# A change to a kernel

A Trainium2 kernel in Tile. Each change is traced through the code before it is run; then its result is given, and at the end why.

## The inputs

From the reference program:

~~~python
kernel_name = 'mk_macaron_d2_jaxref_r8_d034b1'
~~~

The reference program's inputs, by name, type and shape:

~~~text
L0_attn_x: float32 [8, 256, 128]
L0_attn_Wqkv: float32 [384, 128]
L0_attn_Wproj: float32 [128, 128]
L0_attn_bproj: float32 [128]
L0_ffn_norm_g: float32 [128]
L0_ffn_norm_b: float32 [128]
L0_ffn_slot_g: float32 [128]
L0_ffn_slot_b: float32 [128]
L0_ffn_scale: float32 [1]
L0_ffn_slot_embeds: float32 [16, 64, 128]
L0_ffn_Wg: float32 [16, 128, 256]
L0_ffn_bg: float32 [16, 256]
L0_ffn_Wu: float32 [16, 128, 256]
L0_ffn_bu: float32 [16, 256]
L0_ffn_Wd: float32 [16, 256, 128]
L0_ffn_bd: float32 [16, 128]
L1_attn_Wq: float32 [128, 128]
L1_attn_Wk: float32 [128, 128]
L1_attn_Wv: float32 [128, 128]
L1_attn_Wo: float32 [128, 128]
L1_attn_bo: float32 [128]
L1_attn_proj: float32 [16, 32, 8]
L1_ffn_w1_w: float32 [512, 128]
L1_ffn_w1_s: float32 [512]
L1_ffn_w2_w: float32 [512, 128]
L1_ffn_w2_s: float32 [512]
L1_ffn_h1_w: float32 [512, 512]
L1_ffn_h1_s: float32 [512]
L1_ffn_h2_w: float32 [512, 512]
L1_ffn_h2_s: float32 [512]
L1_ffn_w3_w: float32 [128, 512]
L1_ffn_w3_s: float32 [128]
~~~

## The kernel

This version passes the check below. Lines that stand in the diff are not repeated here, as marked.

~~~python
from contextlib import ExitStack
import concourse.bass as bass
import concourse.tile as tile
from concourse import mybir
from concourse.bass import ts
from concourse.masks import make_identity
from concourse._compat import with_exitstack
F32 = mybir.dt.float32
AF = mybir.ActivationFunctionType
ALU = mybir.AluOpType
AX = mybir.AxisListType
P = 128
@with_exitstack
# ... lines 14 to 49 stand in the diff
        if turn[0] % 2:
            nc.vector.tensor_copy(dst, src)
        else:
            nc.scalar.copy(dst, src)
    def load(name, shape, src=None, eng=nc.sync):
# ... lines 55 to 85 stand in the diff
    w1 = load("w1T", [P, NH])
    w2w = load("w2T", [P, NH])
    s1 = load("s1", [P, NO])
# ... lines 89 to 97 stand in the diff
    wv = load("WvT", [P, D])
    wo = load("WoT", [P, D])
    bo = load("bo", [P, D], i["bo"].partition_broadcast(P))
    proj = load("projT", [P, M])
    ident = const.tile([P, P], F32, tag="ident", name="ident")
    make_identity(nc, ident)
    def block_mask(n, value, name):
        w = P // n
        t = const.tile([P, n], F32, tag=name, name=name)
        nc.gpsimd.memset(t, value)
        nc.gpsimd.affine_select(
            out=t, in_=t, compare_op=ALU.is_ge, fill=0.0, base=0,
            pattern=[[-w, n]], channel_multiplier=1,
        )
        nc.gpsimd.affine_select(
            out=t, in_=t, compare_op=ALU.is_ge, fill=0.0, base=w - 1,
            pattern=[[w, n]], channel_multiplier=-1,
        )
        return t
    m16 = block_mask(H, 1.0, "m16")
# ... lines 118 to 164 stand in the diff
        proj.unsqueeze(1).to_broadcast([P, H, M]),
# ... lines 166 to 175 stand in the diff
            got = front(n)
            if before is not None:
# ... lines 178 to 521 stand in the diff
    from concourse.bass_utils import run_bass_kernel_spmd
    def get(name):
        return np.asarray(inputs[name])
    def columns(a):
# ... lines 526 to 540 stand in the diff
        **{k + "T": get("L1_attn_" + k).T for k in ("Wq", "Wk", "Wv", "Wo")},
        "bo": get("L1_attn_bo"),
        "projT": get("L1_attn_proj").transpose(0, 2, 1).reshape(P, -1),
        **{k + "T": get(f"L1_ffn_{k}_w").T for k in ("w1", "w2", "h1", "h2", "w3")},
        "s1": columns(get("L1_ffn_w1_s")),
        "s2": columns(get("L1_ffn_w2_s")),
        "hs1": columns(get("L1_ffn_h1_s")),
        "hs2": columns(get("L1_ffn_h2_s")),
        "s3": get("L1_ffn_w3_s"),
    }
    nc = bacc.Bacc("TRN2", target_bir_lowering=False, num_devices=1)
    arrays, aps = {}, {}
    for name, a in laid.items():
        a = np.ascontiguousarray(a)
        arrays[f"in_{name}"] = a
        aps[name] = nc.dram_tensor(
            f"in_{name}", a.shape, mybir.dt.from_np(a.dtype), kind="ExternalInput"
        ).ap()
    out = nc.dram_tensor("out_0", (8, 256, 128), F32, kind="ExternalOutput").ap()
    with tile.TileContext(nc) as tc:
        macaron_kernel(tc, aps, out)
    return run_bass_kernel_spmd(nc, [arrays], core_ids=[0]).results[0]["out_0"]
~~~

## The check

Each version is built for the chip and then run in the instruction-level simulator with its race detector on. The run must end, and the outputs must be finite and agree with the reference within bounds. A version can fail by a data race, a semaphore race, a deadlock, NaN or inf, wrong values, a read of memory that it has not written, or a refusal by the build. The simulator fills memory that was never written with NaN and refuses most reads of bytes that still belong to an earlier tile. Tile gives a tile its slot at its first write; tiles of one tag take their slots in the order in which the code first writes them, while other ready work may be reordered; a deadlock over slots is found when the kernel is built.

## Change 1, to the kernel above

~~~diff
--- before.py
+++ after.py
@@ -14,36 +14,38 @@
 def macaron_kernel(ctx: ExitStack, tc: tile.TileContext, i: dict, out: bass.AP):
     nc = tc.nc
     B, N, D = out.shape
-    G, BG = 2, 4
     TT = N // P
-    NT = BG * TT
+    NT = B * TT
     E, S, F = 16, 64, 256
     NS = E * S
     NJ = NS // P
     H, DK, M = 16, 8, 32
     NH = 512
     NO = NH // P
+    S1 = S + 1
+    NB = B // 2
     const = ctx.enter_context(tc.tile_pool(name="const", bufs=1))
-    xp = ctx.enter_context(tc.tile_pool(name="xp", bufs=1))
-    yp = ctx.enter_context(tc.tile_pool(name="yp", bufs=2))
+    yp = ctx.enter_context(tc.tile_pool(name="yp", bufs=5))
     ytp = ctx.enter_context(tc.tile_pool(name="ytp", bufs=3))
     b16 = ctx.enter_context(tc.tile_pool(name="b16", bufs=1))
-    b8 = ctx.enter_context(tc.tile_pool(name="b8", bufs=4))
-    w4 = ctx.enter_context(tc.tile_pool(name="w4", bufs=7))
-    w2 = ctx.enter_context(tc.tile_pool(name="w2", bufs=4))
+    b8 = ctx.enter_context(tc.tile_pool(name="b8", bufs=8))
+    w4 = ctx.enter_context(tc.tile_pool(name="w4", bufs=4))
+    wep = ctx.enter_context(tc.tile_pool(name="wep", bufs=3))
     sm = ctx.enter_context(tc.tile_pool(name="sm", bufs=4))
     psa = ctx.enter_context(tc.tile_pool(name="psa", bufs=3, space=bass.MemoryType.PSUM))
     psb = ctx.enter_context(tc.tile_pool(name="psb", bufs=2, space=bass.MemoryType.PSUM))
-    def pa(shape):
-        return psa.tile(shape, F32, tag="a", name="pa")
-    def pb(shape):
-        return psb.tile(shape, F32, tag="b", name="pb")
-    def t4(shape):
-        return w4.tile(shape, F32, tag="w4", name="t4")
-    def t2(shape):
-        return w2.tile(shape, F32, tag="w2", name="t2")
-    def t8(shape):
-        return b8.tile(shape, F32, tag="b8", name="t8")
+    def pa(shape, name="pa"):
+        return psa.tile(shape, F32, tag="a", name=name)
+    def pb(shape, name="pb"):
+        return psb.tile(shape, F32, tag="b", name=name)
+    def t4(shape, name="t4"):
+        return w4.tile(shape, F32, tag="w4", name=name)
+    def t4b(shape, name):
+        return w4.tile(shape, F32, tag="w4b", name=name, bufs=2)
+    def t8(shape, name="t8"):
+        return b8.tile(shape, F32, tag="b8", name=name)
+    def small(shape, name, bufs=None):
+        return sm.tile(shape, F32, tag=name, name=name, bufs=bufs)
     turn = [0]
     def evacuate(dst, src):
         turn[0] += 1
@@ -55,31 +57,23 @@
         t = const.tile(shape, F32, tag=name, name=name)
         eng.dma_start(t, i[name] if src is None else src)
         return t
-    xs = [xp.tile([P, NT, D], F32, tag=f"x{g}", name=f"x{g}") for g in range(G)]
+    x = const.tile([P, NT, D], F32, tag="x", name="x")
     xin = i["L0_attn_x"].rearrange("b (p t) d -> p b t d", t=TT)
     xout = out.rearrange("b (p t) d -> p b t d", t=TT)
-    def x_of(g):
-        return xs[g].rearrange("p (b t) d -> p b t d", t=TT)
-    nc.sync.dma_start(x_of(0), xin[:, 0:BG])
-    se_raw = t4([P, NJ, D])
+    def x_of(b, n=1):
+        return x[:, b * TT : (b + n) * TT, :].rearrange("p (b t) d -> p b t d", t=TT)
+    for q in range(4):
+        nc.sync.dma_start(x_of(2 * q, 2), xin[:, 2 * q : 2 * q + 2])
+    se_raw = t4([P, NJ, D], "se_raw")
     nc.scalar.dma_start(se_raw, i["slot_embeds"].rearrange("(j p) d -> p j d", p=P))
-    ng = load("norm_g", [P, 1])
-    nb = load("norm_b", [P, 1])
-    sg = load("slot_g", [P, 1])
-    sb = load("slot_b", [P, 1])
-    sc = load("scale", [P, 1], i["scale"].partition_broadcast(P))
-    nc.sync.dma_start(x_of(1), xin[:, BG : 2 * BG])
-    wg = const.tile([P, E, F], F32, tag="wg", name="wg")
-    wu = const.tile([P, E, F], F32, tag="wu", name="wu")
-    wd = const.tile([P, E, 2, D], F32, tag="wd", name="wd")
-    bg = load("bg", [P, E, 2], eng=nc.scalar)
-    bu = load("bu", [P, E, 2], eng=nc.scalar)
-    bd = load("bd", [P, E], eng=nc.scalar)
-    for q in range(4):
-        e4 = slice(4 * q, 4 * q + 4)
-        nc.sync.dma_start(wg[:, e4, :], i["Wg"][e4].rearrange("e d f -> d e f"))
-        nc.gpsimd.dma_start(wu[:, e4, :], i["Wu"][e4].rearrange("e d f -> d e f"))
-        nc.sync.dma_start(wd[:, e4], i["Wd"][e4].rearrange("e (c p) o -> p e c o", p=P))
+    sg = load("slot_g", [P, 1], eng=nc.scalar)
+    sb = load("slot_b", [P, 1], eng=nc.scalar)
+    sc = load("scale", [P, 1], i["scale"].partition_broadcast(P), eng=nc.scalar)
+    ng = load("norm_g", [P, 1], eng=nc.scalar)
+    nb = load("norm_b", [P, 1], eng=nc.scalar)
+    bg = load("bg", [P, E, 2], eng=nc.gpsimd)
+    bu = load("bu", [P, E, 2], eng=nc.gpsimd)
+    bd = load("bd", [P, E, D], i["bd"].partition_broadcast(P), eng=nc.gpsimd)
     wqkv = load("WqkvT", [P, 3 * D])
     wproj = load("WprojT", [P, D])
     bproj = load("bproj", [P, D], i["bproj"].partition_broadcast(P))
@@ -89,9 +83,7 @@
     s2 = load("s2", [P, NO])
     hs1 = load("hs1", [P, NO])
     hs2 = load("hs2", [P, NO])
-    h1w = load("h1T", [P, NO, NH], i["h1T"].rearrange("(k p) o -> p k o", p=P))
-    h2w = load("h2T", [P, NO, NH], i["h2T"].rearrange("(k p) o -> p k o", p=P))
-    w3 = load("w3T", [P, NO, D], i["w3T"].rearrange("(k p) o -> p k o", p=P))
+    w3s = load("w3T", [P, NO, D], i["w3T"].rearrange("(k p) o -> p k o", p=P))
     s3 = load("s3", [P, D], i["s3"].partition_broadcast(P))
     wq = load("WqT", [P, D])
     wk = load("WkT", [P, D])
@@ -118,47 +110,52 @@
     half16 = block_mask(H, 0.5, "half16")
     m4 = block_mask(4, 1.0, "m4")
     EPS = 1e-5
-    eps = const.tile([P, 1], F32, tag="eps", name="eps")
-    nc.gpsimd.memset(eps, EPS)
-    eps2 = const.tile([P, 1], F32, tag="eps2", name="eps2")
-    nc.gpsimd.memset(eps2, EPS * EPS)
-    def normalize(y, x, twice):
-        mv = sm.tile([P, NT, 2], F32, tag="mv", name="mv")
-        for t in range(NT):
-            st = sm.tile([P, 6], F32, tag="st", name="st")
+    power = const.tile([P, NJ], F32, tag="power", name="power")
+    nc.gpsimd.memset(power, -0.5)
+    def normalize(y, x, n, twice):
+        mv = small([P, n, 2], "mv")
+        for t in range(n):
+            st = small([P, 6], "st")
             nc.vector.bn_stats(st, x[:, t, :])
             nc.vector.bn_aggr(mv[:, t, :], st)
-        sd = sm.tile([P, NT], F32, tag="sd", name="sd")
-        if twice:
-            nc.scalar.activation(sd, mv[:, :, 1], AF.Sqrt, bias=eps2, scale=1.0 + EPS)
-        else:
-            nc.scalar.activation(sd, mv[:, :, 1], AF.Sqrt, bias=eps, scale=1.0)
-        rs = sm.tile([P, NT], F32, tag="rs", name="rs")
-        nc.vector.reciprocal(rs, sd)
-        for t in range(NT):
-            nc.vector.tensor_scalar(
+        rs = small([P, n], "rs")
+        nc.gpsimd.tensor_scalar(
+            rs, mv[:, :, 1], 1.0 + EPS if twice else 1.0, EPS * EPS if twice else EPS,
+            ALU.mult, ALU.add,
+        )
+        nc.gpsimd.tensor_tensor(rs, rs, power[:, 0:n], ALU.pow)
+        for t in range(n):
+            nc.gpsimd.tensor_scalar(
                 y[:, t, :], x[:, t, :], mv[:, t, 0:1], rs[:, t : t + 1], ALU.subtract, ALU.mult
             )
-    def transposed(y, half, finish):
-        pt = pb([P, 4, P])
-        for t in range(4):
-            nc.tensor.transpose(pt[:, t, :], y[:, 4 * half + t, :], ident)
-        yt = ytp.tile([P, 512], F32, tag="yt", name="yt")
+    def norm(tiles, twice):
+        n = len(tiles)
+        y = yp.tile([P, n, D], F32, tag="y", name="y")
+        normalize(y, x[:, tiles[0] : tiles[0] + n, :], n, twice)
+        return y
+    def transposed(y, n, finish):
+        pt = pb([P, n, P], "pty")
+        for t in range(n):
+            nc.tensor.transpose(pt[:, t, :], y[:, t, :], ident)
+        yt = ytp.tile([P, n * P], F32, tag="yt", name="yt")
         finish(yt, pt.rearrange("p t c -> p (t c)"))
         return yt
     gs = const.tile([P, 1], F32, tag="gs", name="gs")
     bs = const.tile([P, 1], F32, tag="bs", name="bs")
     nc.vector.tensor_mul(gs, sg, sc)
     nc.vector.tensor_mul(bs, sb, sc)
-    se_n = t4([P, NJ, D])
-    normalize(se_n, se_raw, False)
-    seT = const.tile([P, NS], F32, tag="seT", name="seT")
-    pse = pa([P, NJ, P])
+    se_n = t4([P, NJ, D], "se_n")
+    normalize(se_n, se_raw, NJ, False)
+    seT = [const.tile([P, NJ, 2, S], F32, tag=f"seT{k}", name=f"seT{k}") for k in range(2)]
+    pse = pa([P, NJ, P], "pse")
     for j in range(NJ):
         nc.tensor.transpose(pse[:, j, :], se_n[:, j, :], ident)
     nc.vector.tensor_scalar(
-        seT, pse.rearrange("p j c -> p (j c)"), gs, bs, ALU.mult, ALU.add
+        seT[0].rearrange("p j k s -> p (j k s)"), pse.rearrange("p j c -> p (j c)"),
+        gs, bs, ALU.mult, ALU.add,
     )
+    for k in range(2):
+        nc.gpsimd.tensor_copy(seT[1][:, :, k, :], seT[0][:, :, 1 - k, :])
     pbd = const.tile([P, H, M], F32, tag="pbd", name="pbd")
     nc.gpsimd.tensor_tensor(
         pbd,
@@ -166,10 +163,8 @@
         m16.unsqueeze(2).to_broadcast([P, H, M]),
         ALU.mult,
     )
-    s3h = const.tile([P, D], F32, tag="s3h", name="s3h")
-    nc.gpsimd.tensor_scalar(s3h, s3, 0.5, None, ALU.mult)
-    w3s = const.tile([P, NO, D], F32, tag="w3s", name="w3s")
-    nc.gpsimd.tensor_tensor(w3s, w3, s3h.unsqueeze(1).to_broadcast([P, NO, D]), ALU.mult)
+    nc.gpsimd.tensor_scalar(s3, s3, 0.5, None, ALU.mult)
+    nc.gpsimd.tensor_tensor(w3s, w3s, s3.unsqueeze(1).to_broadcast([P, NO, D]), ALU.mult)
     def pipelined(items, front, back):
         before = None
         for n in items:
@@ -178,344 +173,361 @@
                 back(*before)
             before = (n, got)
         back(*before)
-    def moe(g, y):
-        x = xs[g]
+    def dispatch(b, y, slots):
         def affine(dst, src):
             nc.vector.tensor_scalar(dst, src, ng, nb, ALU.mult, ALU.add)
-        yt = [transposed(y, half, affine) for half in range(2)]
-        slots = b16.tile([P, NJ, BG, 2, S], F32, tag="slots", name="slots")
-        comb = [t8([P, NJ, N]) for _ in range(BG)]
-        rsum = sm.tile([P, NT], F32, tag="rsum", name="rsum", bufs=2)
-        ssum = sm.tile([P, NT], F32, tag="ssum", name="ssum", bufs=2)
-        def keys(b):
-            return yt[b // 2][:, (b % 2) * N : (b % 2 + 1) * N]
-        def combine_front(b, t):
-            pl = pa([P, NS])
-            for h in range(2):
-                nc.tensor.matmul(
-                    pl[:, ts(h, 512)], keys(b)[:, ts(t, P)], seT[:, ts(h, 512)],
-                    start=True, stop=True,
-                )
-            mx = sm.tile([P, 1], F32, tag="mx", name="mx")
+        yt = transposed(y, TT, affine)
+        se = seT[b % 2].rearrange("p j k s -> p j (k s)")
+        comb = t8([P, NJ, N], "comb")
+        for h in range(2):
+            pl = pa([P, 4, N], "pl")
+            for j in range(4):
+                nc.tensor.matmul(pl[:, j, :], se[:, 4 * h + j, :], yt, start=True, stop=True)
+            raw = comb[:, 4 * h : 4 * h + 4, :]
+            nc.scalar.copy(raw, pl)
+            mx = small([P, 4], "mx")
             nc.vector.tensor_reduce(mx, pl, AX.X, ALU.max, negate=True)
-            ex = t4([P, NS])
-            n = b * TT + t
-            nc.scalar.activation(ex, pl, AF.Exp, bias=mx, accum_out=ssum[:, n : n + 1])
-            return ex
-        def combine_back(b, t, ex):
-            pt = pa([P, NJ, P])
-            for j in range(NJ):
-                nc.tensor.transpose(pt[:, j, :], ex[:, ts(j, P)], ident)
-            for h in range(2):
-                evacuate(comb[b][:, ts(h, 4), ts(t, P)], pt[:, ts(h, 4), :])
-        def dispatch_front(b, h):
-            pl = pa([P, 4, N])
-            for j in range(4):
-                nc.tensor.matmul(
-                    pl[:, j, :], seT[:, ts(4 * h + j, P)], keys(b), start=True, stop=True
-                )
-            mx = sm.tile([P, 4], F32, tag="mx4", name="mx4")
-            nc.vector.tensor_reduce(mx, pl, AX.X, ALU.max, negate=True)
-            ex = t4([P, 4, N])
-            su = sm.tile([P, 4], F32, tag="su4", name="su4")
+            ex = t4([P, 4, N], "ex")
+            su = small([P, 4], "su")
             for j in range(4):
                 nc.scalar.activation(
-                    ex[:, j, :], pl[:, j, :], AF.Exp,
+                    ex[:, j, :], raw[:, j, :], AF.Exp,
                     bias=mx[:, j : j + 1], accum_out=su[:, j : j + 1],
                 )
-            rs = sm.tile([P, 4], F32, tag="rs4", name="rs4")
+            rs = small([P, 4], "rsu")
             nc.vector.reciprocal(rs, su)
             nc.gpsimd.tensor_tensor(ex, ex, rs.unsqueeze(2).to_broadcast([P, 4, N]), ALU.mult)
-            return ex
-        def dispatch_back(b, h, ex):
-            pt = pa([P, TT, 4, P])
+            pt = pa([P, TT, 4, P], "pt")
+            dm = t4b([P, TT, 4 * P], "dm")
             for t in range(TT):
                 for j in range(4):
                     nc.tensor.transpose(pt[:, t, j, :], ex[:, j, ts(t, P)], ident)
-            dm = t4([P, TT, 4 * P])
+                evacuate(dm[:, t, :], pt[:, t].rearrange("p j c -> p (j c)"))
+            po = pb([P, 4, 2, S], "pos")
             for t in range(TT):
-                evacuate(dm[:, t, :], pt[:, t].rearrange("p j c -> p (j c)"))
-            po = pb([P, 4, P])
-            for t in range(TT):
-                nc.tensor.matmul(
-                    po.rearrange("p j s -> p (j s)"), y[:, b * TT + t, :], dm[:, t, :],
+                nc.tensor.matmul(
+                    po.rearrange("p j k s -> p (j k s)"), y[:, t, :], dm[:, t, :],
                     start=(t == 0), stop=(t == TT - 1),
                 )
+            blocks = slice(1, 3) if b % 2 else slice(0, 4, 3)
             nc.vector.tensor_scalar(
-                slots[:, 4 * h : 4 * h + 4, b].rearrange("p j k s -> p j (k s)"), po, ng, nb,
-                ALU.mult, ALU.add,
-            )
-        steps = []
-        for b in range(BG):
-            for k in range(2):
-                steps += [(dispatch_front, dispatch_back, b, k), (combine_front, combine_back, b, k)]
-        pipelined(steps, lambda s: s[0](*s[2:]), lambda s, ex: s[1](*s[2:], ex))
-        nc.vector.reciprocal(rsum, ssum)
-        nc.vector.tensor_scalar_mul(rsum, rsum, 0.5)
-        def expert_front(e):
-            pe = pa([P, 2, 2, BG * S])
-            rhs = slots[:, e // 2, :, e % 2, :]
-            for k, w in enumerate((wg, wu)):
+                slots[:, 4 * h : 4 * h + 4, b // 2, blocks, 0:S], po, ng, nb, ALU.mult, ALU.add
+            )
+        pm = small([P, N], "pm", bufs=2)
+        nc.vector.tensor_reduce(pm, comb.rearrange("p j n -> p n j"), AX.X, ALU.max)
+        pt = pb([P, TT, P], "ptm")
+        for t in range(TT):
+            nc.tensor.transpose(pt[:, t, :], pm[:, ts(t, P)], ident)
+        mn = small([P, TT], "mn")
+        nc.vector.tensor_reduce(mn, pt, AX.X, ALU.max)
+        pbc = pb([P, N], "pbc")
+        for t in range(TT):
+            nc.tensor.matmul(
+                pbc[:, ts(t, P)], mn[:, t : t + 1].to_broadcast([P, P]), ident,
+                start=True, stop=True,
+            )
+        mb = small([P, N], "mb", bufs=2)
+        nc.scalar.copy(mb, pbc)
+        for h in range(2):
+            raw = comb[:, 4 * h : 4 * h + 4, :]
+            nc.gpsimd.tensor_tensor(
+                raw, raw, mb.unsqueeze(1).to_broadcast([P, 4, N]), ALU.subtract
+            )
+            nc.scalar.activation(raw, raw, AF.Exp)
+        return comb
+    def experts(slots):
+        eo = slots.rearrange("p j a k s -> p j (a k s)").rearrange(
+            "p j (b n) -> p j b n", n=2 * S1
+        )
+        def front(e):
+            we = wep.tile([P, 6 * P], F32, tag="we", name="we")
+            nc.sync.dma_start(we, i["We"][e])
+            rhs = slots[:, e // 2, :, e % 2 :: 2, 0:S]
+            ht = t4([P, 2, B * S], "ht")
+            for c in range(2):
+                pe = pa([P, 2, B * S], "pe")
+                for k in range(2):
+                    nc.tensor.matmul(
+                        pe[:, k, :], we[:, ts(2 * k + c, P)], rhs, start=True, stop=True
+                    )
+                ga = w4.tile([P, B * S], F32, tag="ga", name="ga", bufs=3)
+                nc.scalar.activation(ga, pe[:, 0, :], AF.Gelu, bias=bg[:, e, c : c + 1])
+                nc.vector.scalar_tensor_tensor(
+                    ht[:, c, :], pe[:, 1, :], bu[:, e, c : c + 1], ga, ALU.add, ALU.mult
+                )
+            return we, ht
+        def back(e, got):
+            we, ht = got
+            j, k = e // 2, e % 2
+            po = pb([P, NB, P], "poe")
+            for q in range(NB):
                 for c in range(2):
                     nc.tensor.matmul(
-                        pe[:, k, c, :], w[:, e, ts(c, P)], rhs, start=True, stop=True
+                        po[:, q, :], ht[:, c, ts(q, P)], we[:, ts(4 + c, P)],
+                        start=(c == 0), stop=(c == 1),
                     )
-            ga = t2([P, 2, BG * S])
-            ht = t2([P, 2, BG * S])
-            for c in range(2):
-                nc.scalar.activation(ga[:, c, :], pe[:, 0, c, :], AF.Gelu, bias=bg[:, e, c : c + 1])
-                nc.vector.scalar_tensor_tensor(
-                    ht[:, c, :], pe[:, 1, c, :], bu[:, e, c : c + 1], ga[:, c, :], ALU.add, ALU.mult
-                )
-            return ht
-        def expert_back(e, ht):
-            po = pb([P, BG * S])
-            for c in range(2):
-                nc.tensor.matmul(po, wd[:, e, c, :], ht[:, c, :], start=(c == 0), stop=(c == 1))
-            nc.vector.tensor_scalar(
-                slots[:, e // 2, :, e % 2, :], po.rearrange("p (b s) -> p b s", b=BG),
-                bd[:, e : e + 1], None, ALU.add,
-            )
-        pipelined(range(E), expert_front, expert_back)
-        def out_front(b):
-            pt = pa([P, NJ, P])
+            for u in range(2):
+                rows = slice(u * S, (u + 1) * S)
+                nc.vector.tensor_tensor(
+                    eo[rows, j, (u ^ k) :: 2, 0:D], po[rows],
+                    bd[rows, e, :].unsqueeze(1).to_broadcast([S, NB, D]), ALU.add,
+                )
+            if k:
+                nc.gpsimd.memset(eo[:, j, :, D : D + 1], 2.0)
+        pipelined(range(E), front, back)
+        return eo
+    def combine(b, comb, eo):
+        po = pb([P, TT, 256], "poc")
+        for t in range(TT):
             for j in range(NJ):
-                nc.tensor.transpose(
-                    pt[:, j, :], slots[:, j, b].rearrange("p k s -> p (k s)"), ident
-                )
-            eo = t4([P, NJ, D])
-            for h in range(2):
-                evacuate(eo[:, ts(h, 4), :], pt[:, ts(h, 4), :])
-            return eo
-        def out_back(b, eo):
-            for t in range(TT):
-                n = b * TT + t
-                po = pb([P, D])
-                for j in range(NJ):
-                    nc.tensor.matmul(
-                        po, comb[b][:, j, ts(t, P)], eo[:, j, :],
-                        start=(j == 0), stop=(j == NJ - 1),
-                    )
-                nc.vector.scalar_tensor_tensor(
-                    x[:, n, :], po, rsum[:, n : n + 1], x[:, n, :], ALU.mult, ALU.add
-                )
-        pipelined(range(BG), out_front, out_back)
-    def plus_bias(x, bias):
-        nc.gpsimd.tensor_tensor(x, x, bias.unsqueeze(1).to_broadcast([P, NT, D]), ALU.add)
-    def project(x, b, ot, w):
-        po = pb([P, TT, D])
+                nc.tensor.matmul(
+                    po[:, t, 0 : D + 1], comb[:, j, ts(t, P)], eo[:, j, b, 0 : D + 1],
+                    start=(j == 0), stop=(j == NJ - 1),
+                )
+        rc = small([P, TT], "rc")
+        nc.vector.reciprocal(rc, po[:, :, D])
+        for t in range(TT):
+            n = b * TT + t
+            nc.vector.scalar_tensor_tensor(
+                x[:, n, :], po[:, t, 0:D], rc[:, t : t + 1], x[:, n, :], ALU.mult, ALU.add
+            )
+    def tiles(b, n=1):
+        return list(range(b * TT, (b + n) * TT))
+    def plus_bias(b, bias):
+        xb = x[:, ts(b, TT), :]
+        nc.gpsimd.tensor_tensor(xb, xb, bias.unsqueeze(1).to_broadcast([P, TT, D]), ALU.add)
+    def project(b, ot, w):
+        po = pb([P, TT, D], "pop")
         for t in range(TT):
             nc.tensor.matmul(po[:, t, :], ot[:, ts(t, P)], w, start=True, stop=True)
         xb = x[:, ts(b, TT), :]
         nc.vector.tensor_tensor(xb, po, xb, ALU.add)
-    def linear_attention(g, y):
-        x = xs[g]
-        yt = [transposed(y, half, evacuate) for half in range(2)]
-        plus_bias(x, bproj)
-        def features(b):
-            keys = yt[b // 2][:, (b % 2) * N : (b % 2 + 1) * N]
-            pq = pa([P, 2, 512])
-            kv = pq[:, 0, :].rearrange("p (k t c) -> p k t c", k=2, t=TT)
+    def linear_front(b, y):
+        yt = transposed(y, TT, evacuate)
+        plus_bias(b, bproj)
+        pq = pa([P, 2, 512], "pq")
+        kv = pq[:, 0, :].rearrange("p (k t c) -> p k t c", k=2, t=TT)
+        for t in range(TT):
+            nc.tensor.matmul(
+                kv[:, :, t, :], yt[:, ts(t, P)], wqkv[:, D : 3 * D], start=True, stop=True
+            )
+        nc.tensor.matmul(pq[:, 1, 0:N], wqkv[:, 0:D], yt, start=True, stop=True)
+        kq = t4([P, 2, 2, N], "kq")
+        nc.vector.tensor_scalar(kq[:, :, 1, :], pq[:, :, 0:N], 0.0, None, ALU.min)
+        nc.scalar.activation(kq[:, :, 1, :], kq[:, :, 1, :], AF.Exp)
+        nc.vector.scalar_tensor_tensor(
+            kq[:, :, 0, :], pq[:, :, 0:N], 0.0, kq[:, :, 1, :], ALU.max, ALU.add
+        )
+        v1 = small([P, TT, D + 1], "vl", bufs=2)
+        nc.scalar.copy(v1[:, :, 0:D], kv[:, 1])
+        nc.gpsimd.memset(v1[:, :, D : D + 1], 1.0)
+        return kq, v1
+    def linear_back(b, got):
+        kq, v1 = got
+        pk = pb([P, D + 1], "pk")
+        for t in range(TT):
+            nc.tensor.matmul(
+                pk, kq[:, 0, 0, ts(t, P)], v1[:, t, :], start=(t == 0), stop=(t == TT - 1)
+            )
+        kv = small([P, D + H], "kvl", bufs=2)
+        nc.vector.tensor_tensor(
+            kv[:, 0:D].rearrange("p (h d) -> p h d", h=H),
+            pk[:, 0:D].rearrange("p (h d) -> p h d", h=H),
+            m16.unsqueeze(2).to_broadcast([P, H, DK]), ALU.mult,
+        )
+        nc.vector.tensor_scalar(kv[:, D : D + H], m16, pk[:, D : D + 1], None, ALU.mult)
+        po = pb([P, TT, 256], "pol")
+        for t in range(TT):
+            nc.tensor.matmul(
+                po[:, t, 0 : D + H], kq[:, 1, 0, ts(t, P)], kv, start=True, stop=True
+            )
+        project(b, divided(po, D, H, 1e-6), wproj)
+    def divided(po, at, n, eps):
+        rd = small([P, TT, n], "rd")
+        nc.vector.tensor_scalar(rd, po[:, :, at : at + n], eps, None, ALU.add)
+        nc.vector.reciprocal(rd, rd)
+        oh = small([P, TT, D], "oh", bufs=2)
+        nc.vector.tensor_tensor(
+            oh.rearrange("p t (h d) -> p t h d", h=n),
+            po[:, :, 0:D].rearrange("p t (h d) -> p t h d", h=n),
+            rd.unsqueeze(3).to_broadcast([P, TT, n, D // n]), ALU.mult,
+        )
+        pt = pb([P, TT, P], "pto")
+        for t in range(TT):
+            nc.tensor.transpose(pt[:, t, :], oh[:, t, :], ident)
+        ot = small([P, N], "ot", bufs=2)
+        evacuate(ot, pt.rearrange("p t c -> p (t c)"))
+        return ot
+    def glu_in(y):
+        yt = transposed(y, 4, evacuate)
+        h0 = t8([P, NO, 512], "h0")
+        for o in range(NO):
+            ph = pa([P, 2, 512], "ph")
+            nc.tensor.matmul(ph[:, 0, :], w1[:, ts(o, P)], yt, start=True, stop=True)
+            nc.tensor.matmul(ph[:, 1, :], w2w[:, ts(o, P)], yt, start=True, stop=True)
+            si = w4.tile([P, 512], F32, tag="ga", name="si", bufs=3)
+            nc.scalar.activation(si, ph[:, 0, :], AF.Silu, scale=s1[:, o : o + 1])
+            nc.vector.scalar_tensor_tensor(
+                h0[:, o, :], ph[:, 1, :], s2[:, o : o + 1], si, ALU.mult, ALU.mult
+            )
+        return h0
+    def hidden(h, w, s):
+        to = t8([P, NO, 512], "h")
+        for o in range(NO):
+            ph = pa([P, 512], "ph1")
+            for c in range(NO):
+                nc.tensor.matmul(
+                    ph, w[:, c, ts(o, P)], h[:, c, :], start=(c == 0), stop=(c == NO - 1)
+                )
+            nc.scalar.activation(to[:, o, :], ph, AF.Gelu, scale=s[:, o : o + 1])
+        return to
+    def glu_out(k, h):
+        po = pb([P, 4, D], "pog")
+        for t in range(4):
+            for c in range(NO):
+                nc.tensor.matmul(
+                    po[:, t, :], h[:, c, ts(t, P)], w3s[:, c, :],
+                    start=(c == 0), stop=(c == NO - 1),
+                )
+        xk = x[:, 4 * k : 4 * k + 4, :]
+        nc.vector.tensor_tensor(xk, po, xk, ALU.add)
+    def favor_front(b, y):
+        yt = transposed(y, TT, evacuate)
+        plus_bias(b, bo)
+        pq = pa([P, 2, 2, N], "pq")
+        nc.tensor.matmul(pq[:, 0, 0, :], wq, yt, start=True, stop=True)
+        nc.tensor.matmul(pq[:, 0, 1, :], wk, yt, start=True, stop=True)
+        for t in range(TT):
+            nc.tensor.matmul(
+                pq[:, 1, 0, ts(t, P)], yt[:, ts(t, P)], wv, start=True, stop=True
+            )
+        qk = t4b([P, 2, 2, N], "qk")
+        nc.scalar.activation(qk[:, 0], pq[:, 0], AF.Copy, scale=DK ** -0.5)
+        nc.gpsimd.tensor_tensor(qk[:, 1], qk[:, 0], qk[:, 0], ALU.mult)
+        v1 = small([P, TT, 4, M + 1], "v1", bufs=2)
+        for t in range(TT):
+            nc.vector.tensor_copy(
+                v1[:, t, :, 0:M], pq[:, 1, 0, ts(t, P)].rearrange("p (c d) -> p c d", c=4)
+            )
+        nc.gpsimd.memset(v1[:, :, :, M : M + 1], 1.0)
+        phi = [t4([P, TT, 512], "phi") for _ in range(2)]
+        for k in (1, 0):
             for t in range(TT):
-                nc.tensor.matmul(
-                    kv[:, :, t, :], keys[:, ts(t, P)], wqkv[:, D : 3 * D], start=True, stop=True
-                )
-            nc.tensor.matmul(pq[:, 1, 0:N], wqkv[:, 0:D], keys, start=True, stop=True)
-            kq = t4([P, 2, 512])
-            low = t2([P, 2, N])
-            nc.vector.tensor_scalar(low, pq[:, :, 0:N], 0.0, None, ALU.min)
-            nc.scalar.activation(low, low, AF.Exp)
-            nc.vector.scalar_tensor_tensor(
-                kq[:, :, 0:N], pq[:, :, 0:N], 0.0, low, ALU.max, ALU.add
-            )
-            v1 = sm.tile([P, TT, D + 1], F32, tag="v1", name="v1")
-            nc.scalar.copy(v1[:, :, 0:D], kv[:, 1])
-            nc.gpsimd.memset(v1[:, :, D : D + 1], 1.0)
-            return kq, v1
-        def sums(b, kq, v1):
-            pk = pb([P, D + 1])
+                pw = pa([P, 2, 512], "pw")
+                nc.tensor.matmul(
+                    pw[:, 0, :], qk[:, 0, k, ts(t, P)], pbd.rearrange("p h m -> p (h m)"),
+                    start=True, stop=True,
+                )
+                nc.tensor.matmul(
+                    pw[:, 1, 0:H], qk[:, 1, k, ts(t, P)], half16, start=True, stop=True
+                )
+                xw = pw[:, 0, :].rearrange("p (h m) -> p h m", h=H)
+                mx = small([P, H], "mx16")
+                nc.vector.tensor_reduce(mx, xw, AX.X, ALU.max)
+                nc.vector.tensor_tensor(mx, pw[:, 1, 0:H], mx, ALU.add)
+                u = phi[k][:, t, :]
+                nc.vector.tensor_tensor(
+                    u.rearrange("p (h m) -> p h m", h=H), xw,
+                    mx.unsqueeze(2).to_broadcast([P, H, M]), ALU.subtract,
+                )
+                nc.scalar.activation(u, u, AF.Exp)
+                nc.gpsimd.tensor_scalar(u, u, 1e-6, None, ALU.add)
+        return v1, phi
+    def favor_back(b, got):
+        v1, phi = got
+        pk = pb([P, 4, M + 1], "pkf")
+        for c in range(4):
             for t in range(TT):
                 nc.tensor.matmul(
-                    pk, kq[:, 0, ts(t, P)], v1[:, t, :], start=(t == 0), stop=(t == TT - 1)
-                )
-            m = m16.unsqueeze(2).to_broadcast([P, H, DK])
-            nc.vector.tensor_tensor(
-                kq[:, 0, N : N + D].rearrange("p (h d) -> p h d", h=H),
-                pk[:, 0:D].rearrange("p (h d) -> p h d", h=H), m, ALU.mult,
-            )
-            nc.vector.tensor_scalar(
-                kq[:, 0, N + D : N + 2 * D].rearrange("p (h d) -> p h d", h=H),
-                m, pk[:, D : D + 1], None, ALU.mult,
-            )
-        def divide(b, kq):
-            pn = pb([P, 2, N])
-            for k in range(2):
-                nc.tensor.matmul(
-                    pn[:, k, :], kq[:, 0, N + k * D : N + (k + 1) * D], kq[:, 1, 0:N],
-                    start=True, stop=True,
-                )
-            den = t2([P, N])
-            nc.vector.tensor_scalar(den, pn[:, 1, :], 1e-6, None, ALU.add)
-            nc.vector.reciprocal(den, den)
-            nc.vector.tensor_tensor(kq[:, 1, N : 2 * N], pn[:, 0, :], den, ALU.mult)
-        got = [features(b) for b in range(BG)]
-        for b in range(BG):
-            sums(b, *got[b])
-        for b in range(BG):
-            divide(b, got[b][0])
-        for b in range(BG):
-            project(x, b, got[b][0][:, 1, N : 2 * N], wproj)
-    def glu(g, y):
-        x = xs[g]
-        yt = [transposed(y, half, evacuate) for half in range(2)]
-        h0 = [t8([P, NO, 512]) for _ in range(2)]
-        for k in range(2):
-            for o in range(NO):
-                ph = pa([P, 2, 512])
-                nc.tensor.matmul(ph[:, 0, :], w1[:, ts(o, P)], yt[k], start=True, stop=True)
-                nc.tensor.matmul(ph[:, 1, :], w2w[:, ts(o, P)], yt[k], start=True, stop=True)
-                si = t2([P, 512])
-                nc.scalar.activation(si, ph[:, 0, :], AF.Silu, scale=s1[:, o : o + 1])
-                nc.vector.scalar_tensor_tensor(
-                    h0[k][:, o, :], ph[:, 1, :], s2[:, o : o + 1], si, ALU.mult, ALU.mult
-                )
-        def hidden(h, w, s):
-            to = t8([P, NO, 512])
-            for o in range(NO):
-                ph = pa([P, 512])
-                for c in range(NO):
-                    nc.tensor.matmul(
-                        ph, w[:, c, ts(o, P)], h[:, c, :], start=(c == 0), stop=(c == NO - 1)
-                    )
-                nc.scalar.activation(to[:, o, :], ph, AF.Gelu, scale=s[:, o : o + 1])
-            return to
-        h1 = [hidden(h, h1w, hs1) for h in h0]
-        h2 = [hidden(h, h2w, hs2) for h in h1]
-        for k in range(2):
-            po = pb([P, 4, D])
-            for t in range(4):
-                for c in range(NO):
-                    nc.tensor.matmul(
-                        po[:, t, :], h2[k][:, c, ts(t, P)], w3s[:, c, :],
-                        start=(c == 0), stop=(c == NO - 1),
-                    )
-            xk = x[:, 4 * k : 4 * k + 4, :]
-            nc.vector.tensor_tensor(xk, po, xk, ALU.add)
-    def favor_attention(g, y):
-        x = xs[g]
-        yt = [transposed(y, half, evacuate) for half in range(2)]
-        plus_bias(x, bo)
-        def heads(b):
-            keys = yt[b // 2][:, (b % 2) * N : (b % 2 + 1) * N]
-            pq = pa([P, 2, 2, N])
-            nc.tensor.matmul(pq[:, 0, 0, :], wq, keys, start=True, stop=True)
-            nc.tensor.matmul(pq[:, 0, 1, :], wk, keys, start=True, stop=True)
-            for t in range(TT):
-                nc.tensor.matmul(
-                    pq[:, 1, 0, ts(t, P)], keys[:, ts(t, P)], wv, start=True, stop=True
-                )
-            qk = t4([P, 2, 2, N])
-            nc.scalar.activation(qk[:, 0], pq[:, 0], AF.Copy, scale=DK ** -0.5)
-            nc.gpsimd.tensor_tensor(qk[:, 1], qk[:, 0], qk[:, 0], ALU.mult)
-            v1 = sm.tile([P, TT, 4, M + 1], F32, tag="v1", name="v1")
-            for t in range(TT):
-                nc.vector.tensor_copy(
-                    v1[:, t, :, 0:M], pq[:, 1, 0, ts(t, P)].rearrange("p (c d) -> p c d", c=4)
-                )
-            nc.gpsimd.memset(v1[:, :, :, M : M + 1], 1.0)
-            return qk, v1
-        def phi_front(step):
-            qk, v1, phi, k, t = step
-            pw = pa([P, 2, 512])
-            nc.tensor.matmul(
-                pw[:, 0, :], qk[:, 0, k, ts(t, P)], pbd.rearrange("p h m -> p (h m)"),
-                start=True, stop=True,
-            )
-            nc.tensor.matmul(
-                pw[:, 1, 0:H], qk[:, 1, k, ts(t, P)], half16, start=True, stop=True
-            )
-            xw = pw[:, 0, :].rearrange("p (h m) -> p h m", h=H)
-            mx = sm.tile([P, H], F32, tag="mx16", name="mx16")
-            nc.vector.tensor_reduce(mx, xw, AX.X, ALU.max)
-            nc.vector.tensor_tensor(mx, pw[:, 1, 0:H], mx, ALU.add)
-            u = phi[k][:, t, :]
-            nc.vector.tensor_tensor(
-                u.rearrange("p (h m) -> p h m", h=H), xw,
-                mx.unsqueeze(2).to_broadcast([P, H, M]), ALU.subtract,
-            )
-            nc.scalar.activation(u, u, AF.Exp)
-            nc.gpsimd.tensor_scalar(u, u, 1e-6, None, ALU.add)
-        def sums(v1, phi):
-            pk = pb([P, 4, M + 1])
+                    pk[:, c, :], phi[1][:, t, ts(c, P)], v1[:, t, c, :],
+                    start=(t == 0), stop=(t == TT - 1),
+                )
+        kv = small([P, 4, M + 4], "kv", bufs=2)
+        nc.vector.tensor_tensor(
+            kv[:, :, 0:M].rearrange("p c (j d) -> p c j d", j=4),
+            pk[:, :, 0:M].rearrange("p c (j d) -> p c j d", j=4),
+            m4.unsqueeze(1).unsqueeze(3).to_broadcast([P, 4, 4, DK]), ALU.mult,
+        )
+        nc.vector.tensor_tensor(
+            kv[:, :, M : M + 4], pk[:, :, M : M + 1].to_broadcast([P, 4, 4]),
+            m4.unsqueeze(1).to_broadcast([P, 4, 4]), ALU.mult,
+        )
+        pt = pa([P, TT, 4, P], "ptq")
+        qt = t4b([P, TT, 4, P], "qt")
+        for t in range(TT):
             for c in range(4):
-                for t in range(TT):
-                    nc.tensor.matmul(
-                        pk[:, c, :], phi[1][:, t, ts(c, P)], v1[:, t, c, :],
-                        start=(t == 0), stop=(t == TT - 1),
-                    )
-            kv = sm.tile([P, 4, M + 4], F32, tag="kv", name="kv")
+                nc.tensor.transpose(pt[:, t, c, :], phi[0][:, t, ts(c, P)], ident)
+            evacuate(qt[:, t], pt[:, t])
+        po = pb([P, TT, 4, M + 4], "pof")
+        for t in range(TT):
             for c in range(4):
-                nc.vector.tensor_tensor(
-                    kv[:, c, 0:M].rearrange("p (j d) -> p j d", j=4),
-                    pk[:, c, 0:M].rearrange("p (j d) -> p j d", j=4),
-                    m4.unsqueeze(2).to_broadcast([P, 4, DK]), ALU.mult,
-                )
-                nc.vector.tensor_scalar(kv[:, c, M : M + 4], m4, pk[:, c, M : M + 1], None, ALU.mult)
-            pt = pa([P, TT, 4, P])
-            qt = t4([P, TT, 4, P])
-            for t in range(TT):
-                for c in range(4):
-                    nc.tensor.transpose(pt[:, t, c, :], phi[0][:, t, ts(c, P)], ident)
-                evacuate(qt[:, t], pt[:, t])
-            return kv, qt
-        def divide(kv, qt):
-            po = pb([P, TT, 4, M + 4])
-            for t in range(TT):
-                for c in range(4):
-                    nc.tensor.matmul(
-                        po[:, t, c, :], qt[:, t, c, :], kv[:, c, :], start=True, stop=True
-                    )
-            rd = sm.tile([P, TT * 4, 4], F32, tag="rd", name="rd")
-            pof = po.rearrange("p t c n -> p (t c) n")
-            nc.vector.tensor_scalar(rd, pof[:, :, M : M + 4], 1e-6 * M, None, ALU.add)
-            nc.vector.reciprocal(rd, rd)
-            oh = sm.tile([P, TT * 4, M], F32, tag="oh", name="oh", bufs=2)
-            nc.vector.tensor_tensor(
-                oh.rearrange("p c (j d) -> p c j d", j=4),
-                pof[:, :, 0:M].rearrange("p c (j d) -> p c j d", j=4),
-                rd.unsqueeze(3).to_broadcast([P, TT * 4, 4, DK]), ALU.mult,
-            )
-            pt = pb([P, TT, P])
-            for t in range(TT):
-                nc.tensor.transpose(
-                    pt[:, t, :], oh[:, 4 * t : 4 * t + 4, :].rearrange("p c d -> p (c d)"), ident
-                )
-            ot = sm.tile([P, N], F32, tag="ot", name="ot", bufs=2)
-            evacuate(ot, pt.rearrange("p t c -> p (t c)"))
-            return ot
-        def front(b):
-            qk, v1 = heads(b)
-            phi = [t4([P, TT, 512]) for _ in range(2)]
-            for k in (1, 0):
-                for t in range(TT):
-                    phi_front((qk, v1, phi, k, t))
-            return v1, phi
-        def back(b, got):
-            project(x, b, divide(*sums(*got)), wo)
-        pipelined(range(BG), front, back)
-    layers = [moe, linear_attention, moe, glu, favor_attention, glu]
-    def norm(n, g):
-        y = yp.tile([P, NT, D], F32, tag="y", name="y")
-        normalize(y, xs[g], layers[n] is moe)
-        return y
-    ys = [norm(0, g) for g in range(G)]
-    for n, layer in enumerate(layers):
-        for g in range(G):
-            layer(g, ys[g])
-            if n + 1 < len(layers):
-                ys[g] = norm(n + 1, g)
-            else:
-                nc.sync.dma_start(xout[:, g * BG : (g + 1) * BG], x_of(g))
+                nc.tensor.matmul(
+                    po[:, t, c, :], qt[:, t, c, :], kv[:, c, :], start=True, stop=True
+                )
+        rd = small([P, TT * 4, 4], "rdf")
+        pof = po.rearrange("p t c n -> p (t c) n")
+        nc.vector.tensor_scalar(rd, pof[:, :, M : M + 4], 1e-6 * M, None, ALU.add)
+        nc.vector.reciprocal(rd, rd)
+        oh = small([P, TT, D], "oh", bufs=2)
+        nc.vector.tensor_tensor(
+            oh.rearrange("p t (c j d) -> p (t c) j d", c=4, j=4),
+            pof[:, :, 0:M].rearrange("p c (j d) -> p c j d", j=4),
+            rd.unsqueeze(3).to_broadcast([P, TT * 4, 4, DK]), ALU.mult,
+        )
+        pt2 = pb([P, TT, P], "pto")
+        for t in range(TT):
+            nc.tensor.transpose(pt2[:, t, :], oh[:, t, :], ident)
+        ot = small([P, N], "ot", bufs=2)
+        evacuate(ot, pt2.rearrange("p t c -> p (t c)"))
+        project(b, ot, wo)
+    def moe(ys, after):
+        slots = b16.tile([P, NJ, NB, 4, S1], F32, tag="slots", name="slots")
+        combs = [dispatch(b, ys[b], slots) for b in range(B)]
+        eo = experts(slots)
+        for b in range(B):
+            combine(b, combs[b], eo)
+            after(b)
+    ys = [norm(tiles(b), True) for b in range(B)]
+    waiting = []
+    nexts = {}
+    def then_linear(b):
+        waiting.append((b, linear_front(b, norm(tiles(b), False))))
+        if len(waiting) > 1:
+            linear_done()
+    def linear_done():
+        b, got = waiting.pop(0)
+        linear_back(b, got)
+        nexts[b] = norm(tiles(b), True)
+    moe(ys, then_linear)
+    linear_done()
+    h1w, h2w = [], []
+    def then_glu(b):
+        if b == 0:
+            for w, name in ((h1w, "h1T"), (h2w, "h2T")):
+                t = t8([P, NO, NH], name)
+                nc.sync.dma_start(t, i[name].rearrange("(k p) o -> p k o", p=P))
+                w.append(t)
+        if b % 2:
+            nexts[b // 2] = norm(tiles(b - 1, 2), False)
+    moe([nexts[b] for b in range(B)], then_glu)
+    def glu(ys, after):
+        for q in range(2):
+            ks = (2 * q, 2 * q + 1)
+            h = [glu_in(ys[k]) for k in ks]
+            h = [hidden(a, h1w[0], hs1) for a in h]
+            h = [hidden(a, h2w[0], hs2) for a in h]
+            for k, a in zip(ks, h):
+                glu_out(k, a)
+                after(k)
+    def then_favor(k):
+        for b in (2 * k, 2 * k + 1):
+            nexts[b] = norm(tiles(b), False)
+    glu([nexts[k] for k in range(NB)], then_favor)
+    pipelined(range(B), lambda b: favor_front(b, nexts[b]), favor_back)
+    glu(
+        [norm(tiles(2 * k, 2), False) for k in range(NB)],
+        lambda k: nc.sync.dma_start(xout[:, 2 * k : 2 * k + 2], x_of(2 * k, 2)),
+    )
 def kernel(**inputs):
     import numpy as np
     import concourse.bacc as bacc
@@ -526,15 +538,23 @@
         a = a.reshape(*a.shape[:-1], -1, P)
         return np.moveaxis(a, -1, 0)
     f0 = "L0_ffn_"
+    wd = get(f0 + "Wd")
     laid = {
         "L0_attn_x": get("L0_attn_x"),
         "slot_embeds": get(f0 + "slot_embeds").reshape(-1, P),
         **{k: get(f0 + k).reshape(P, 1) for k in ("norm_g", "norm_b", "slot_g", "slot_b")},
         "scale": get(f0 + "scale"),
-        **{k: get(f0 + k) for k in ("Wg", "Wu", "Wd")},
+        "We": np.concatenate(
+            [
+                get(f0 + "Wg"),
+                get(f0 + "Wu"),
+                wd.reshape(wd.shape[0], 2, P, P).transpose(0, 2, 1, 3).reshape(-1, P, 2 * P),
+            ],
+            axis=2,
+        ),
         "bg": columns(get(f0 + "bg")),
         "bu": columns(get(f0 + "bu")),
-        "bd": get(f0 + "bd").T,
+        "bd": get(f0 + "bd"),
         "WqkvT": get("L0_attn_Wqkv").T,
         "WprojT": get("L0_attn_Wproj").T,
         "bproj": get("L0_attn_bproj"),
~~~

### Trace

1. Hunks in order.
 - Pools: `xp`, `w2` go; `yp` bufs=5, `b8` 8, `w4` 4 with tags `w4b` (2) and `ga` (3), `wep` 3. PSUM stays `psa` 3, `psb` 2.
 - Loads: one `x` [P,16,128]; expert weights are streamed as `We`; `bd` becomes [P,16,128].
 - `normalize` uses pow on GpSimd; `norm(tiles, twice)` takes a `y` tile; `seT` becomes two copies.
 - `w3s` and `s3` are scaled in place.
 - `moe` is split into `dispatch`, `experts`, `combine` and an `after` callback; `slots` has padded blocks of 65 and is reused as `eo`.
 - Linear attention, glu and favor become per-batch functions; the driver interleaves them through callbacks.
 - Host: `We` is concatenated and `bd` is untransposed.

2. Does PSUM fit? The largest `a` tile is 4096 B (`pl`, `pq`, `pse`), so 3 × 2 banks. Every `b` tile is at most 2048 B (`pos`, `poe`, `poc`), so 2 × 1. The total is 8 banks, which is all there are.

3. SBUF in bytes per partition, padded to 32.
 - const: x 8192, bd 8192, seT 8192, w1/w2 4096, w3s 2048, wq–wo 2048, pbd 2048, wqkv 1536, wproj, bproj, s3, bo and ident 2560, the rest 928; sum 39,840.
 - `yp` 5×2048 = 10,240; `ytp` 6,144; `slots` 8·4·4·65·4 = 33,280; `b8` 65,536; `w4` 16,384 + 8,192 + 6,144 = 30,720; `wep` 9,216.
 - `sm`: pm, mb, oh, ot 8,192; vl 2,112; v1 2,112; kvl and kv 2,304; rd and rdf 1,024; mx16 256; mv 256; st, rs, mx, su, rsu, mn, rc 896; sum 17,152.
 - Total 212,128. The Trainium skill's SBUF page leaves about 208 KiB, so it fits by about 700 B, provided `make_identity` keeps nothing.

4. Does writing `eo` over `slots` destroy input that is still needed? For e=0 (k=0) the read is blocks 0 and 2. `back(0)` writes `eo[rows, j, (u ^ k) :: 2, 0:D]`: rows 0–63 of even batches cover blocks 0 and 1, and block 1 is input of e=1. `pipelined` issues `front(1)` before `back(0)`, so e=1's matmuls have their read traced first and Tile orders the write behind it. e=14/15 go the same way: `front(15)` precedes `back(14)`. The memset of column 128 is under `if k:`, after both reads.

5. Do the block positions agree? Even b stores to `slice(0, 4, 3)`: expert k=0 in block 0, k=1 in block 3. Odd b uses `seT[1]`, with halves swapped, and `slice(1, 3)`: k=1 in block 1, k=0 in block 2. `e % 2 :: 2` picks 0,2 or 1,3. With k=1, u=0 is the odd batch, matching `u ^ k`. The swapped `seT` makes `comb` rows agree. Column D holds 2.0, so `rc` is 0.5/sum; the halving survives.

6. Does the first `ys` list stall? Eight `norm` calls have 5 slots; y5 waits for y0. y0 is read by `dispatch(0)`, whose first `b` tile, `pty`, is the first of that tag in the code and depends only on y0. `mv` and `rs` held by norms 5–7 need 3 of 4 slots, and dispatch uses `rsu`, not `rs`. Work can go past the waiting norms, so this one moves on.

7. Does the `y` tag survive the first `moe` with `then_linear`? Call `norm(tiles(b), False)` L(b) and `nexts[b] = norm(tiles(b), True)` M(b). The code order is:
 - b=0: L0; `len(waiting) > 1` is false.
 - b=1: L1, then `linear_done` gives M0.
 - b=2: L2, M1. b=3: L3, M2. b=4: L4, M3. b=5: L5, M4.
 - b=6: L6 is next.
 Each L is released after `transposed` in its `linear_front`. Each M is read only in the second `moe([nexts[b] for b in range(B)], then_glu)`, by its dispatch. So when L6 needs its first write, M0..M4 hold all 5 slots.

8. Can M0 be released while L6 waits, by work running ahead? M0's first reader is `transposed(y, TT, affine)` in the second dispatch(0), which writes `pb([P, n, P], "pty")`, tag `b`. Tiles of one tag are first written in code order. Earlier in that order stands L6's own `pty` from `linear_front(6, ...)`, and that transpose reads L6. So L6 waits for M0's release; M0's release waits for dispatch(0)'s `pty`; that waits its turn behind L6's `pty`; that waits for L6. The cycle closes. The different `name=` strings do not help, since `pb` always passes `tag="b"`.

9. Could another order of slots break it? L0..L5 are already counted as free, and M tiles have no other reader, so the count of 5 is at its most favourable. Six held M tiles would need M5 and L7 too; the shortage starts with L6. There is no loop-time escape, because all the code is unrolled.

10. Other slot places. In the first `glu`, F3 may wait for the y of k=2, whose `glu_in` and `pty` do not depend on F3; F5 waits for `favor_front(0)`, and `pog` of k=2 and 3 does not read F5, so both open. `b8` after `h1T` and `h2T` leaves 6 slots for 2+2+2 tiles, provided slots come from a free pool. `phi` takes 4 of 4, released by `back` one step later.

11. Operand legality: GpSimd instructions touch only SBUF (`rs`, `raw`, `ex`, `x`, `mb`), and each VectorE instruction takes at most one PSUM tensor. GpSimd `ALU.pow` is something the Trainium skill does not say either way.

12. Weighing: the cycle of steps 7 and 8 depends on no timing, since every schedule respects tag order and the five held slots. The narrow space total and pow are lesser risks. The forecast is that the build finds a deadlock over the `y` slots at L6.

Verdict before the run: it deadlocks (chance of passing: 7 in 100).

### Result

The version deadlocked.

~~~text
DeadlockException: Deadlock detected!
Tile we_2922 (needed by I-2923, InstDMACopy from kernel.py::244) is waiting for a slot of tag 'we' (without tag= or offset=, a tile's tag is its name) of pool 'wep' (bufs=3); all of that tag's slots are held by we_2854, we_2869, we_2895.
Tile y_1960 (needed by I-1971, InstTensorScalarPtr from kernel.py::128) is waiting for a slot of tag 'y' (without tag= or offset=, a tile's tag is its name) of pool 'yp' (bufs=5); all of that tag's slots are held by y_1578, y_1665, y_1752, y_1839, y_1926.
If the tiles on a line above must be live at the same time, raise bufs= for their tag or give some of them another tag.
  line 580, in kernel: with tile.TileContext(nc) as tc:
~~~

## Trying a fix

Steps 7 and 8 found it: `y_1960` is L6, and `y_1578` to `y_1926` are M0 to M4, all of `bufs=5`. The `we` line is the stalled second `moe`. Only about 700 B remain, so M norms must follow every L, as the first list's norms precede `dispatch`.

~~~diff
--- before.py
+++ after.py
@@ -498,5 +498,4 @@
         b, got = waiting.pop(0)
         linear_back(b, got)
-        nexts[b] = norm(tiles(b), True)
     moe(ys, then_linear)
     linear_done()
@@ -510,5 +509,5 @@
         if b % 2:
             nexts[b // 2] = norm(tiles(b - 1, 2), False)
-    moe([nexts[b] for b in range(B)], then_glu)
+    moe([norm(tiles(b), True) for b in range(B)], then_glu)
     def glu(ys, after):
         for q in range(2):
~~~

Each L now leaves its slot in its own `linear_front`, with no M before it. M5 waits for M0, whose `dispatch(0)` has its `pty` behind finished work only, as in the first list. No bytes are added. Left are the later waits of step 10, `h2T` waiting for the second `comb`, the tight SBUF total and numerical faults that the deadlock hid; a pass is likelier than not. Chance of passing: 80 in 100.

The patched version passed the check.

The pass confirms that the cycle is gone and that no later slot wait closes; the patched version was not run on a chip. The patch cures the fault for the check. It gives up tracing M0 to M5 between the L norms: their first writes now follow L7's, as those of M6 and M7 did before. "M norms must follow every L" is too strong: four M tiles and one L fit five slots. Each norm could also stand just before its dispatch.

## Why change 1 failed

The deciding rule is the one in the check: tiles of one tag are first written in code order, and a tile gets its slot at that write. A wait for a slot is therefore safe only if what frees the slot does not itself wait, by data or by a turn in some tag's order, for the waiting tile or for work that needs it. Before the change `yp` held one tile per group, two in all, and each next `norm` came after the layer that read the group's previous one.

On a chip. The build stops while the instructions are being ordered, so no program exists and nothing reaches a chip.

The trace in hindsight. Steps 7 and 8 decided it: M0 to M4 held, L6 waiting, and the `pty` order closing the ring.

Step 9 is false where it says six held M tiles "would need M5 and L7 too": M5 is made by the `linear_done` right after `linear_front(6)`, before L7. Step 1 is false in calling `glu` one of the "per-batch functions": `glu_in` and `glu_out` take four tiles, two batches.

The space sum recounts to 212,128 bytes. The patched version keeps the pools and `ALU.pow`, so its pass settles both doubts for the build and simulator. It also keeps `then_favor`, both `glu` calls and the `b8` count of step 10, so the waits expected there to open did not deadlock.

To carry over. When a callback makes tiles early for a later phase, count how many are held at each trip against `bufs`, and check whether the readers that free a held tile wait, by data or by their turn in another tag, for work that needs the waiting tile. Standing later in the code is not enough: in the first list `dispatch(0)` follows y5, which waits for y0, but no earlier `pty` reads y5.
